# A change to a kernel

A Trainium2 kernel in raw Bass. Each change is traced through the code before it is run; then its result is given, and at the end why.

## The inputs

From the reference program:

~~~python
kernel_name = 'mk_adaln_d1_jaxref_r4_d2d41f'
~~~

The reference program's inputs, by name, type and shape:

~~~text
L0_attn_X: float32 [4, 512, 512]
L0_attn_W_in: float32 [512, 1536]
L0_attn_b_in: float32 [1536]
L0_attn_W_out: float32 [512, 512]
L0_attn_b_out: float32 [512]
L0_attn_gamma: float32 [512]
L0_attn_beta: float32 [512]
L0_ffn_W_up: float32 [512, 512]
L0_ffn_W_down: float32 [512, 512]
L0_ffn_W_gate: float32 [8, 512]
L0_ffn_W_expert: float32 [512, 512]
L0_c: float32 [4, 512]
L0_wmod: float32 [512, 3072]
~~~

## The kernel

This version passes the check below. Parts that the changes do not touch are left out, as marked.

~~~python
import concourse.bass as bass
from concourse import mybir
from contextlib import ExitStack
P = 128
B, S, D = 4, 512, 512
NT = S // P
NC = D // P
ROT = D // 4
NE = 8
NCOMP = 6
EPS = 1e-5
MIN_GATE = 0.25
IDENTITY_WEIGHT = 0.5
COL_GAMMA, COL_BETA, COL_BQ, COL_C, COL_WG = 0, NC, 2 * NC, 3 * NC, 3 * NC + NC * B
COLS = COL_WG + NC * NE
WK, WV, WQ, WO = range(4)
WUP, WEXP, WDOWN = WK, WV, WQ
X_PAIR, Y_PAIR = (0, 1), (2, 3)
Q_BANKS = (4, 5, 2, 3)
O_BANKS = (4, 5, 2, 3)
U_BANKS = (4, 5)
E_BANKS = (0, 1, 2, 3)
D_BANKS = (4, 5)
T_BANKS = (6, 7)
SUM_BANK = 6
SMALL_BANK = 7
def build(nc, X, cols, ident, rot, w, wmod, brow, out):
    f32 = mybir.dt.float32
    f32r = mybir.dt.float32r
    ALU = mybir.AluOpType
    ACT = mybir.ActivationFunctionType
# ... lines 32 to 35 left out
    ROW_CA, ROW_SA, ROW_GA, ROW_GB = range(4)
    mod_rows = nc.dram_tensor("mod_rows", (4, B, D), f32, kind="Internal").ap()
    ctx = ExitStack()
    with ctx:
        def sb(name, shape, dt=f32):
            return ctx.enter_context(nc.sbuf_tensor(name, shape, dt))
        def sem(name):
            return ctx.enter_context(nc.semaphore(name))
# ... lines 44 to 110 left out
        ps = ctx.enter_context(nc.psum_tensor("ps", [P, 8, 512], f32))
# ... lines 112 to 155 left out
        kv_ps, kb_s, kv_sb = sem("kv_ps"), sem("kb_s"), sem("kv_sb")
        nsq_s, rnm_s, wgt_s = sem("nsq_s"), sem("rnm_s"), sem("wgt_s")
        kprod, kcross, krot, kacc = (sem(n) for n in ("kprod", "kcross", "krot", "kacc"))
        a_ps, a_sb, ab_sb = sem("a_ps"), sem("a_sb"), sem("ab_sb")
# ... lines 160 to 172 left out
        def wait(eng, s, v):
            if v > 0:
                eng.wait_ge(s, v)
        def tok(b, t):
            return slice((b * NT + t) * D, (b * NT + t + 1) * D)
        def x_slot(b):
            return xs[:, b * NT * D:(b + 1) * NT * D]
        def h_row_of(g, t):
            return hb[:, g % 2, t, :]
        def kv_pair(b, t):
            return Y_PAIR if t == 2 or (b == 0 and t == 0) else X_PAIR
        def before_on_pair(b, t):
            n = b * NT + t
            while n > 0:
                n -= 1
                if kv_pair(n // NT, n % NT) == kv_pair(b, t):
                    return n
            return None
        N_CONST = 3 * 16
        HALF = D // 2
        LAST_PARTS = [(0, slice(0, D), 4), (1, slice(0, D), 5), (2, slice(0, D), 6), (3, slice(0, HALF), 7), (3, slice(HALF, D), 4)]
        W_ORDER = (WK, WV, WQ, WO, WUP, WEXP, WDOWN)
# ... lines 195 to 224 left out
            def load_x(b):
                sp.wait_ge(x_in, b * 16)
                sp.dma_start(x_slot(b).rearrange("p (t d) -> p t d", t=NT), x_batch[b]).then_inc(x_in, 16)
            def load_modulation(b):
                sp.wait_ge(h1_s, b * NT)
                sp.dma_start(ca_bc[:], mod_rows[ROW_CA, b:b + 1, :].to_broadcast([P, D])).then_inc(ca_in, 16)
                sp.dma_start(sa_bc[:], mod_rows[ROW_SA, b:b + 1, :].to_broadcast([P, D])).then_inc(ca_in, 16)
            def load_gate_b(b):
                sp.wait_ge(x2_dve, b * 2 + 2)
                sp.wait_ge(x2_pool, b * 2 + 2)
                sp.dma_start(gate_bc[:, b * D:(b + 1) * D],
                             mod_rows[ROW_GB, b:b + 1, :].to_broadcast([P, D])).then_inc(gb_in[b], 16)
# ... lines 237 to 268 left out
        def _(pool):
            def power(dst, src, n, s):
                nc.gpsimd.tensor_tensor(dst, src, expo[:, 0:n], ALU.pow).then_inc(s, 1)
            def rstd_x(g):
                pool.wait_ge(xve_s, g + 1)
                power(xrs[:], xve[:], NT, xrs_s)
            def rstd_h(g, t0, n):
                pool.wait_ge(hve_s, g * NT + t0 + n)
                wait(pool, z_s, g * NT)
                nc.gpsimd.tensor_tensor(hrs[:, t0:t0 + n], hve[:, t0:t0 + n], expo[:, 0:n], ALU.pow).then_inc(hrs_s, n)
            def low_part(i, hi_ready, counts, s):
                for k in range(NC):
                    pool.wait_ge(hi_ready, counts[k])
                    nc.gpsimd.tensor_tensor(w_lo[:, W_ORDER[i], k, :], w_raw[i][:, k * D:(k + 1) * D],
                                            w_hi[:, W_ORDER[i], k, :].bitcast(f32), ALU.subtract).then_inc(s, 1)
            def weight(b, t):
                n = b * NT + t
                pool.wait_ge(nsq_s, n * 2 + 2)
                wait(pool, wgt_s, n - 1)
                power(rnm[:, t % 2, :], nsq[:, t % 2, :], 2, rnm_s)
                pool.wait_ge(rnm_s, n + 1)
                wait(pool, kacc, n - 1)
                nc.gpsimd.tensor_tensor(wgt[:, t % 2:t % 2 + 1], rnm[:, t % 2, 0:1], rnm[:, t % 2, 1:2],
                                        ALU.mult).then_inc(wgt_s, 1)
            def x2_out(b, t):
                pool.wait_ge(o_y, b * NT + t + 1)
                h = h_row_of(b, t)
                nc.gpsimd.tensor_tensor(h, h, gate_bc[:, b * D:(b + 1) * D], ALU.mult).then_inc(og_pool, 1)
                pool.wait_ge(og_pool, b * 2 + t - 1)
                nc.gpsimd.tensor_tensor(xs[:, tok(b, t)], xs[:, tok(b, t)], h, ALU.add).then_inc(x2_pool, 1)
            def base(g, t):
                pool.wait_ge(z_s, g * NT + t + 1)
                h = h_row_of(g, t)
                nc.gpsimd.tensor_tensor(h, h, bo_bc[:], ALU.add).then_inc(base_s, 1)
            def scale_rows(g, t):
                pool.wait_ge(xn_s, g * NT + t + 1)
                if g >= 2:
                    pool.wait_ge(x2_dve if t < 2 else x2_pool, (g - 2) * 2 + t % 2 + 1)
                if t == 0:
                    pool.wait_ge(ca_in, g * 32)
                nc.gpsimd.tensor_tensor(h_row_of(g, t), z[:, t, :], ca_bc[:], ALU.mult).then_inc(scaled_s, 1)
            def attention(b):
# ... lines 311 to 313 left out
                if b == 0:
# ... lines 315 to 324 left out
                    rstd_x(2)
                else:
                    if b < B - 1:
                        scale_rows(b + 1, 0)
# ... lines 329 to 340 left out
                    weight(b, 2)
                    weight(b, 3)
                pool.wait_ge(afold, b * 3 + 3)
                if b == 0:
                    pool.wait_ge(const_in, N_CONST)
                    pool.wait_ge(wlo_out, NC)
                    for t in range(NT):
                        base(0, t)
                if b < B - 1:
                    for t in range(NT):
                        base(b + 1, t)
                else:
                    low_part(5, whi, (3,) * NC, wlo_expert)
            pool.wait_ge(cst, 4)
            rstd_x(0)
            rstd_h(0, 0, 2)
            rstd_h(0, 2, 2)
            low_part(0, whi_k, (1, 2, 3, 4), wlo_k)
            low_part(2, whi, (1,) * NC, wlo_q)
            for b in range(B):
                attention(b)
            rstd_h(B + 1, 0, NT)
            x2_out(B - 1, 2)
            x2_out(B - 1, 3)
            low_part(6, whi, (5,) * NC, wlo_down)
            for g in range(B + 2, 2 * B):
                rstd_h(g, 0, NT)
        @block.scalar
        def _(act):
            def split_hi(i):
                act.wait_ge(w_in[i], 16)
                if i in (4, 5):
                    act.wait_ge(kv_ps, B * NT)
                if i == 6:
                    act.wait_ge(q_ps, B * NC)
                nc.scalar.activation(w_hi[:, W_ORDER[i]].rearrange("p k n -> p (k n)"), w_raw[i], ACT.Copy).then_inc(whi, 1)
            def norm_sums(b, t):
                n = b * NT + t
                wait(act, rnm_s, n - 1)
                k_rows, v_rows = ps[:, kv_pair(b, t)[0], :], v_sb[:, t % 2, :]
                for i, (src, ready) in enumerate(((k_rows, kb_s), (v_rows, kv_sb))):
                    act.wait_ge(ready, n + 1)
                    wait(act, nsq_s, n * 2 + i)
                    nc.scalar.activation(sqj[:], src, ACT.Square,
                                         accum_out=nsq[:, t % 2, i:i + 1]).then_inc(nsq_s, 1)
            def split_hi_k(k):
                act.wait_ge(wkv_in[k][0], 16)
                nc.scalar.activation(w_hi[:, WK, k, :], w_raw[0][:, k * D:(k + 1) * D], ACT.Copy).then_inc(whi_k, 1)
            def x_sums(g):
                act.wait_ge(x_in, g * 16 + 16)
                for t in range(NT):
                    wait(act, xsum_s, (g - 2) * 2 * NT + t)
                    nc.scalar.activation(xjunk[:], xs[:, tok(g, t)], ACT.Identity,
                                         accum_out=xsum[:, t:t + 1]).then_inc(xsum_s, 1)
            def x_squares(g):
                act.wait_ge(xmn_s, g - 1)
                for t in range(NT):
                    act.wait_ge(xsum_s, (g - 2) * 2 * NT + NT + t)
                    nc.scalar.activation(xjunk[:], xs[:, tok(g, t)], ACT.Square, bias=xmn[:, t:t + 1],
                                         accum_out=xss[:, t:t + 1]).then_inc(xsum_s, 1)
            def normalise_x(g):
                wait(act, t_ps, g * NC)
                act.wait_ge(xnm_s, g + 1)
                for t in range(NT):
                    nc.scalar.activation(z[:, t, :], xs[:, tok(g, t)], ACT.Identity, bias=xnm[:, t:t + 1],
                                         scale=xrs[:, t:t + 1]).then_inc(xn_s, 1)
            def normalise(g, t0, n):
                act.wait_ge(hnm_s, g * NT + t0 + n)
                if t0 == 0:
                    wait(act, t_ps, g * NC)
                for t in range(t0, t0 + n):
                    src = h_row_of(g, t) if g < B else xs[:, tok(g - B, t)]
                    nc.scalar.activation(z[:, t, :], src, ACT.Identity, bias=hnm[:, t:t + 1],
                                         scale=hrs[:, t:t + 1]).then_inc(z_s, 1)
            def t_evac(g, c):
                n = g * NC + c
                act.wait_ge(t_ps, n + 1)
                whole = ps[:, T_BANKS[c % 2], :]
                if g >= B:
                    j = (g - B) * NC + c
                    scale, bias = cb_col[:, j:j + 1], sb_col[:, j:j + 1]
                else:
                    scale, bias = col[:, COL_GAMMA + c:COL_GAMMA + c + 1], col[:, COL_BETA + c:COL_BETA + c + 1]
                nc.scalar.activation(whole, whole, ACT.Identity, bias=bias, scale=scale).then_inc(t_full, 1)
                act.wait_ge(t_full, n + 1)
                nc.scalar.activation(t_hi[:, g % 2, c, :], whole, ACT.Copy).then_inc(t_his, 1)
            def q_evac(b, c):
                n = b * NC + c
                act.wait_ge(q_ps, n + 1)
                if c == 0:
                    act.wait_ge(ab_sb, b + 1)
                whole = ps[:, Q_BANKS[c], :]
                nc.scalar.activation(whole, whole, ACT.Identity,
                                     bias=ab_col[:, c:c + 1], scale=a_col[:, c:c + 1]).then_inc(q_full, 1)
                act.wait_ge(q_full, n + 1)
                nc.scalar.activation(g_hi[:, c, :], whole, ACT.Copy).then_inc(q_his, 1)
            def u_evac(b, c):
                act.wait_ge(u_ps, b * NC + c + 1)
                nc.scalar.activation(g_hi[:, c, :], ps[:, U_BANKS[c % 2], :], ACT.Relu).then_inc(u_his, 1)
            def e_evac(b, t):
                act.wait_ge(e_ps, b * NT + t + 1)
                if t == 0:
                    act.wait_ge(rsum_s, b + 1)
                if b == B - 1 and t >= 2:
                    act.wait_ge(eg_s, 2 * (t - 2) + 2)
                else:
                    wait(act, d_y, (b * NT + t - 2) * 2 + 1)
                nc.scalar.activation(es[:, t % 2, :], ps[:, E_BANKS[t], :], ACT.Copy,
                                     scale=rsum[:, t:t + 1]).then_inc(es_s, 1)
            def attention(b):
                if b > 0:
                    for c in range(NC):
                        q_evac(b - 1, c)
                norm_sums(b, 0)
                if b == 0:
                    normalise_x(1)
                elif b + 2 < B:
                    x_sums(b + 2)
                    x_squares(b + 2)
                norm_sums(b, 1)
                if b == 0:
                    split_hi(3)
                    x_sums(2)
                    x_squares(2)
                elif b < B - 1:
                    normalise(b + 1, 0, 2)
                norm_sums(b, 2)
                if b == 0:
                    normalise(1, 0, 2)
                    normalise(1, 2, 2)
                elif b < B - 1:
                    normalise(b + 1, 2, 2)
                else:
                    normalise(B, 0, NT)
                norm_sums(b, 3)
                if b == B - 1:
                    split_hi(5)
                for c in range(NC):
                    t_evac(b + 1, c)
                if b + 2 < B:
                    normalise_x(b + 2)
            act.wait_ge(col_in, 16)
            nc.scalar.activation(sc_t[:, 0, :], col[:, COL_C:COL_C + NC * B], ACT.Exp, scale=-1.0).then_inc(c_exp, 1)
            nc.scalar.activation(wg_r[:, :, 0:NE], col[:, COL_WG:COLS].rearrange("p (k e) -> p k e", k=NC),
                                 ACT.Copy).then_inc(wg_hi_s, 1)
            normalise_x(0)
            normalise(0, 0, 2)
            normalise(0, 2, 2)
            act.wait_ge(mod_ps, 5)
            nc.scalar.activation(gate_abs, ps[0:B, 4:6, :], ACT.Abs, scale=2.0).then_inc(g2_s, 1)
            for c in range(NC):
                split_hi_k(c)
                t_evac(0, c)
            split_hi(2)
            act.wait_ge(mod_sb, 6)
            for b in range(B):
                attention(b)
            def ffn(b):
                last = b == B - 1
                act.wait_ge(lg_ps, b + 1)
                nc.scalar.activation(lgt, ps[0:2 * NE, SMALL_BANK, :], ACT.Copy).then_inc(lg_t, 1)
                for c in range(NC):
                    u_evac(b, c)
                    if c == 1:
                        act.wait_ge(top_s, b * 5 + 5)
                        nc.scalar.activation(tex[:], tdif[:], ACT.Exp).then_inc(ex_s, 1)
                if not last:
                    normalise(b + B + 1, 0, NT)
                for c in range(NC):
                    if not last:
                        t_evac(b + B + 1, c)
                    if c % 2 or last:
                        e_evac(b, c // 2 if not last else c)
                if not last:
                    e_evac(b, 2)
                    e_evac(b, 3)
            split_hi(4)
            for c in range(NC):
                q_evac(B - 1, c)
            split_hi(6)
            for b in range(B):
                ffn(b)
        @block.vector
        def _(dve):
            v = nc.vector
            def split_lo(i):
                dve.wait_ge(whi, 4)
                r = W_ORDER[i]
                v.tensor_tensor(w_lo[:, r].rearrange("p k n -> p (k n)"), w_raw[i],
                                w_hi[:, r].rearrange("p k n -> p (k n)").bitcast(f32), ALU.subtract).then_inc(wlo, 1)
            def split_lo_out(k):
                dve.wait_ge(whi, 2)
                v.tensor_tensor(w_lo[:, WO, k, :], w_raw[3][:, k * D:(k + 1) * D],
                                w_hi[:, WO, k, :].bitcast(f32), ALU.subtract).then_inc(wlo_out, 1)
            def x_stats(g):
                dve.wait_ge(x_in, g * 16 + 16)
                for t in range(NT):
                    v.bn_stats(xst[:, t, :], xs[:, tok(g, t)]).then_inc(xst_s, 1)
            def x_aggr(g):
                for t in range(NT):
                    dve.wait_ge(xst_s, g * NT + t + 1)
                    v.bn_aggr(xmv[:, t, :], xst[:, t, :]).then_inc(xmv_s, 1)
                dve.wait_ge(xmv_s, g * NT + NT)
                v.tensor_scalar(xve[:], xmv[:, :, 1], EPS, None, ALU.add).then_inc(xve_s, 1)
            def x_mean(g):
                dve.wait_ge(xsum_s, (g - 2) * 2 * NT + NT)
                v.tensor_scalar(xmn[:], xsum[:], -1.0 / D, None, ALU.mult).then_inc(xmn_s, 1)
            def x_var(g):
                dve.wait_ge(xsum_s, (g - 1) * 2 * NT)
                v.tensor_scalar(xve[:], xss[:], 1.0 / D, EPS, ALU.mult, ALU.add).then_inc(xve_s, 1)
            def x_shift(g):
                dve.wait_ge(xrs_s, g + 1)
                wait(dve, xn_s, g * NT)
                if g < 2:
                    v.scalar_tensor_tensor(xnm[:], xmv[:, :, 0], -1.0, xrs[:], ALU.mult, ALU.mult).then_inc(xnm_s, 1)
                else:
                    dve.wait_ge(xmn_s, g - 1)
                    v.tensor_tensor(xnm[:], xmn[:], xrs[:], ALU.mult).then_inc(xnm_s, 1)
            def h_row(g, t):
                n = g * NT + t
                h = h_row_of(g, t)
                if g == 0:
                    dve.wait_ge(scaled0_s, t + 1)
                    v.tensor_tensor(h, h, ps[:, 3, :], ALU.add).then_inc(h1_s, 1)
                else:
                    dve.wait_ge(scaled_s, n + 1 - NT)
                    if t == 0:
                        dve.wait_ge(ca_in, g * 32)
                    v.tensor_tensor(h, h, sa_bc[:], ALU.add).then_inc(h1_s, 1)
            def h_stats(g, t):
                dve.wait_ge(h1_s, g * NT + t + 1)
                v.bn_stats(hst[:, t, :], h_row_of(g, t)).then_inc(hst_s, 1)
            def x2_rows(g, t):
                if t == 0:
                    dve.wait_ge(x2_dve, (g - B + 1) * 2)
                    dve.wait_ge(x2_pool, (g - B + 1) * 2)
                v.bn_stats(hst[:, t, :], xs[:, tok(g - B, t)]).then_inc(hst_s, 1)
            def h_aggr(g, t0, n):
                for t in range(t0, t0 + n):
                    dve.wait_ge(hst_s, g * NT + t + 1)
                    v.bn_aggr(hmv[:, t, :], hst[:, t, :]).then_inc(hmv_s, 1)
                dve.wait_ge(hmv_s, g * NT + t0 + n)
                v.tensor_scalar(hve[:, t0:t0 + n], hmv[:, t0:t0 + n, 1], EPS, None, ALU.add).then_inc(hve_s, n)
            def h_shift(g, t0, n):
                dve.wait_ge(hrs_s, g * NT + t0 + n)
                v.scalar_tensor_tensor(hnm[:, t0:t0 + n], hmv[:, t0:t0 + n, 0], -1.0, hrs[:, t0:t0 + n],
                                       ALU.mult, ALU.mult).then_inc(hnm_s, n)
            def t_split(g, c):
                dve.wait_ge(t_his, g * NC + c + 1)
                v.tensor_tensor(t_lo[:, g % 2, c, :], ps[:, T_BANKS[c % 2], :], t_hi[:, g % 2, c, :].bitcast(f32),
                                ALU.subtract).then_inc(t_los, 1)
            def kv_rows(b, t):
                n = b * NT + t
                k_bank, v_bank = kv_pair(b, t)
                dve.wait_ge(kv_ps, n + 1)
                v.tensor_tensor(ps[:, k_bank, :], ps[:, k_bank, :], bkv_bc[:, 0, :], ALU.add).then_inc(kb_s, 1)
                wait(dve, nsq_s, (n - 1) * 2)
                v.tensor_tensor(v_sb[:, t % 2, :], ps[:, v_bank, :], bkv_bc[:, 1, :], ALU.add).then_inc(kv_sb, 1)
            def kv_products(b, t):
                n = b * NT + t
                k, val = ps[:, kv_pair(b, t)[0], :], v_sb[:, t % 2, :]
                dve.wait_ge(kv_sb, n + 1)
                dve.wait_ge(nsq_s, n * 2 + 1)
                v.tensor_tensor(cross[:, 0:ROT], k[:, 0:ROT], val[:, ROT:2 * ROT], ALU.mult).then_inc(kcross, 1)
                v.tensor_tensor(cross[:, ROT:2 * ROT], k[:, ROT:2 * ROT], val[:, 0:ROT], ALU.mult).then_inc(kcross, 1)
                wait(dve, kacc, n)
                v.tensor_tensor(prod[:, 0:D], k, val, ALU.mult).then_inc(kprod, 1)
                dve.wait_ge(kcross, n * 2 + 2)
                v.tensor_tensor(prod[:, D + ROT:D + 2 * ROT], cross[:, 0:ROT], cross[:, ROT:2 * ROT],
                                ALU.add).then_inc(krot, 1)
                dve.wait_ge(kprod, n + 1)
                v.tensor_tensor(prod[:, D:D + ROT], prod[:, 0:ROT], prod[:, ROT:2 * ROT], ALU.subtract).then_inc(krot, 1)
                dve.wait_ge(krot, n * 3 + 2)
                v.tensor_tensor(prod[:, D:D + 2 * ROT], prod[:, D:D + 2 * ROT], rot_sb[:, t, :],
                                ALU.mult).then_inc(krot, 1)
            def kv_sum(b, t):
                n = b * NT + t
                dve.wait_ge(krot, n * 3 + 3)
                dve.wait_ge(wgt_s, n + 1)
                if t == 0:
                    wait(dve, a_ps, b)
                    v.tensor_scalar(acc[:], prod[:], wgt[:, 0:1], None, ALU.mult).then_inc(kacc, 1)
                else:
                    dve.wait_ge(kacc, n)
                    v.scalar_tensor_tensor(acc[:], prod[:], wgt[:, t % 2:t % 2 + 1], acc[:],
                                           ALU.mult, ALU.add).then_inc(kacc, 1)
            def a_pairs(b):
                dve.wait_ge(kacc, b * NT + NT)
                blocks = acc[:].rearrange("p (g i r) -> p g i r", g=3, i=2)
                v.tensor_tensor(fold, blocks[:, 0:3:2, 0, :], blocks[:, 0:3:2, 1, :], ALU.add).then_inc(afold, 1)
                dve.wait_ge(afold, b * 3 + 1)
                v.tensor_tensor(pair[:, 0, :], fold[:, 0, :], fold[:, 1, :], ALU.add).then_inc(afold, 1)
                v.tensor_tensor(pair[:, 1, :], fold[:, 0, :], fold[:, 1, :], ALU.subtract).then_inc(afold, 1)
            def a_evac(b):
                dve.wait_ge(a_ps, b + 1)
                v.tensor_scalar(a_col[:], ps[:, SUM_BANK, 0:NC], 1.0 - IDENTITY_WEIGHT, IDENTITY_WEIGHT,
                                ALU.mult, ALU.add).then_inc(a_sb, 1)
                dve.wait_ge(a_sb, b + 1)
                v.tensor_tensor(ab_col[:], a_col[:], col[:, COL_BQ:COL_BQ + NC], ALU.mult).then_inc(ab_sb, 1)
            def q_split(b, c):
                dve.wait_ge(q_his, b * NC + c + 1)
                v.tensor_tensor(g_lo[:, c, :], ps[:, Q_BANKS[c], :], g_hi[:, c, :].bitcast(f32),
                                ALU.subtract).then_inc(q_los, 1)
            def o_evac(b, t):
                n = b * NT + t
                dve.wait_ge(o_ps, n + 1)
                dve.wait_ge(base_s, n + 1)
                h = h_row_of(b, t)
                v.tensor_tensor(h, ps[:, O_BANKS[t], :], h, ALU.add).then_inc(o_y, 1)
            def x2_out(b, t):
                dve.wait_ge(o_y, b * NT + t + 1)
                h = h_row_of(b, t)
                v.tensor_tensor(h, h, gate_bc[:, b * D:(b + 1) * D], ALU.mult).then_inc(og_dve, 1)
                dve.wait_ge(og_dve, b * 2 + t + 1)
                v.tensor_tensor(xs[:, tok(b, t)], xs[:, tok(b, t)], h, ALU.add).then_inc(x2_dve, 1)
            def finish_rows(b):
                o_evac(b, 0)
                o_evac(b, 1)
                x2_out(b, 0)
                o_evac(b, 2)
                x2_out(b, 1)
                o_evac(b, 3)
            def attention(b):
                if b > 0:
                    a_evac(b - 1)
                    for c in range(NC):
                        q_split(b - 1, c)
                if b == 0:
                    x_stats(1)
                    x_aggr(1)
                    dve.wait_ge(const_in, N_CONST)
                    dve.wait_ge(row_out, 32)
                kv_rows(b, 0)
                if b == 0:
                    x_shift(1)
                kv_products(b, 0)
                if b > 0:
                    finish_rows(b - 1)
                    if b + 2 < B:
                        x_mean(b + 2)
                kv_sum(b, 0)
                if 0 < b < B - 1:
                    h_row(b + 1, 0)
                    h_row(b + 1, 1)
                elif b == B - 1:
                    for t in range(NT):
                        x2_rows(B, t)
                    h_aggr(B, 0, NT)
                kv_rows(b, 1)
                if b > 0 and b + 2 < B:
                    x_var(b + 2)
                kv_products(b, 1)
                if 0 < b < B - 1:
                    h_stats(b + 1, 0)
                    h_stats(b + 1, 1)
                    h_row(b + 1, 2)
                    h_row(b + 1, 3)
                    h_stats(b + 1, 2)
                    h_stats(b + 1, 3)
                    h_aggr(b + 1, 0, NT)
                elif b == 0:
                    h_row(1, 0)
                    h_row(1, 1)
                    h_stats(1, 0)
                    h_stats(1, 1)
                    h_aggr(1, 0, 2)
                    x_mean(2)
                else:
                    h_shift(B, 0, NT)
                kv_sum(b, 1)
                if 0 < b < B - 1:
                    h_shift(b + 1, 0, NT)
                kv_rows(b, 2)
                if b == 0:
                    h_shift(1, 0, 2)
                    h_row(1, 2)
                    h_row(1, 3)
                    h_stats(1, 2)
                    h_stats(1, 3)
                    h_aggr(1, 2, 2)
                kv_products(b, 2)
                if b == 0:
                    h_shift(1, 2, 2)
                if b + 2 < B and b > 0:
                    x_shift(b + 2)
                kv_sum(b, 2)
                kv_rows(b, 3)
                kv_products(b, 3)
# ... lines 729 to 760 left out
            def scale_row0(t):
                dve.wait_ge(bc_ps, 1)
                dve.wait_ge(xn_s, t + 1)
                v.tensor_tensor(h_row_of(0, t), z[:, t, :], ps[:, 2, :], ALU.mult).then_inc(scaled0_s, 1)
# ... lines 765 to 784 left out
            def split_v(k):
                raw, hi = w_raw[1][:, k * D:(k + 1) * D], w_hi[:, WV, k, :]
                dve.wait_ge(wkv_in[k][1], 16)
                v.tensor_copy(hi, raw).then_inc(whi_v, 1)
                dve.wait_ge(whi_v, k + 1)
                v.tensor_tensor(w_lo[:, WV, k, :], raw, hi.bitcast(f32), ALU.subtract).then_inc(wlo_v, 1)
# ... lines 791 to 800 left out
            t_split(0, 1)
            for c in range(2, NC):
                split_v(c)
                t_split(0, c)
            for b in range(B):
                attention(b)
                if b == 0:
                    dve.wait_ge(ga_in, B * 16)
            def routing(b):
                dve.wait_ge(lg_ps2, b + 1)
                v.tensor_copy(lg2[:], ps[:, SMALL_BANK, 0:NT * 2 * NE].rearrange("p (t e) -> p t e", t=NT)).then_inc(lg_s, 1)
                dve.wait_ge(lg_s, b * 2 + 1)
                v.tensor_tensor(lg[:], lg2[:, :, 0:NE], lg2[:, :, NE:2 * NE], ALU.add).then_inc(lg_s, 1)
                dve.wait_ge(lg_s, b * 2 + 2)
                for t in range(NT):
                    v.max(top8[:, t, :], lg[:, t, :]).then_inc(top_s, 1)
                dve.wait_ge(top_s, b * 5 + 4)
                v.tensor_tensor(tdif[:], top8[:, :, 0:2], top8[:, :, 0:1].to_broadcast([P, NT, 2]),
                                ALU.subtract).then_inc(top_s, 1)
            def routing_sum(b):
                dve.wait_ge(ex_s, b + 1)
                v.tensor_tensor(tsum[:], tex[:, :, 0], tex[:, :, 1], ALU.add).then_inc(lg_sum, 1)
                dve.wait_ge(lg_sum, b * 3 + 1)
                v.reciprocal(trec[:], tsum[:]).then_inc(lg_sum, 1)
                dve.wait_ge(lg_sum, b * 3 + 2)
                v.tensor_tensor(trw[:], tex[:], trec[:].rearrange("p (t o) -> p t o", o=1).to_broadcast([P, NT, 2]),
                                ALU.mult).then_inc(lg_sum, 1)
                dve.wait_ge(lg_sum, b * 3 + 3)
                v.tensor_tensor(rsum[:], trw[:, :, 0], trw[:, :, 1], ALU.add).then_inc(rsum_s, 1)
            def u_split(b, c):
                dve.wait_ge(u_his, b * NC + c + 1)
                v.scalar_tensor_tensor(g_lo[:, c, :], ps[:, U_BANKS[c % 2], :], 0.0, g_hi[:, c, :].bitcast(f32),
                                       ALU.max, ALU.subtract).then_inc(u_los, 1)
            def add_experts(t):
                n = (B - 1) * NT + t
                e, x = es[:, t % 2, :], xs[:, tok(B - 1, t)]
                dve.wait_ge(es_s, n + 1)
                v.tensor_tensor(e, e, gate_bc[:, (B - 1) * D:], ALU.mult).then_inc(eg_s, 1)
                dve.wait_ge(eg_s, 2 * t + 1)
                v.tensor_tensor(x, x, e, ALU.add).then_inc(eg_s, 1)
            def d_evac_last(i):
                t, part, bank = LAST_PARTS[i]
                y, x = hb[:, 0, t, part], xs[:, tok(B - 1, t)][:, part]
                dve.wait_ge(d_ps, (B - 1) * NT + i + 1)
                v.tensor_tensor(y, ps[:, bank, part], gate_bc[:, (B - 1) * D:][:, part], ALU.mult).then_inc(d_y, 1)
                dve.wait_ge(d_y, (B - 1) * NT * 2 + i + 1)
                v.tensor_tensor(x, x, y, ALU.add).then_inc(last_out, 1)
            def d_evac(b, t):
                n = b * NT + t
                y = hb[:, 0, t, :]
                dve.wait_ge(d_ps, n + 1)
                dve.wait_ge(es_s, n + 1)
                v.tensor_tensor(y, ps[:, D_BANKS[t % 2], :], es[:, t % 2, :], ALU.add).then_inc(d_y, 1)
                dve.wait_ge(d_y, n * 2 + 1)
                v.tensor_tensor(y, y, gate_bc[:, b * D:(b + 1) * D], ALU.mult).then_inc(d_y, 1)
                dve.wait_ge(d_y, n * 2 + 2)
                v.tensor_tensor(xs[:, tok(b, t)], xs[:, tok(b, t)], y, ALU.add).then_inc(out_s, 1)
            def ffn(b):
                last = b == B - 1
                for c in range(NC):
                    u_split(b, c)
                    if c == 0:
                        routing(b)
                    if 0 < b < B - 1:
                        x2_rows(b + B + 1, c)
                    if c == 1:
                        routing_sum(b)
                if 0 < b < B - 1:
                    h_aggr(b + B + 1, 0, NT)
                    h_shift(b + B + 1, 0, NT)
                dve.wait_ge(gb_in[b], 16)
                for c in range(NC):
                    if not last:
                        t_split(b + B + 1, c)
                        if c % 2:
                            d_evac(b, c // 2)
                    else:
                        add_experts(c)
                if not last:
                    d_evac(b, 2)
                    d_evac(b, 3)
                else:
                    for i in range(len(LAST_PARTS)):
                        d_evac_last(i)
            a_evac(B - 1)
            for c in range(NC):
                q_split(B - 1, c)
            split_lo(4)
            for t in range(NT):
                x2_rows(B + 1, t)
            h_aggr(B + 1, 0, NT)
            finish_rows(B - 1)
            h_shift(B + 1, 0, NT)
            for b in range(B):
                ffn(b)
        @block.tensor
        def _(pe):
            mm = nc.tensor.matmul
            def three(dst, l_hi, l_lo, r_hi, r_lo, start, stop):
                mm(dst, l_hi, r_hi, start=start, stop=False)
                mm(dst, l_hi, r_lo, start=False, stop=False)
                return mm(dst, l_lo, r_hi, start=False, stop=stop)
            def mod_row(bank, src, sems):
                for k in range(NC):
                    pe.wait_ge(sems[k % len(sems)], 16)
                    last = mm(ps[0:B, bank, :], sc[:, k * B:(k + 1) * B], src[:, k * D:(k + 1) * D],
                              start=(k == 0), stop=(k == NC - 1))
                last.then_inc(mod_ps, 1)
            def mod_col(bank, src, s):
                pe.wait_ge(s, 16)
                for c in range(NC):
                    for k in range(NC):
                        last = mm(ps[:, bank, c * B:(c + 1) * B], src[:, k * D + c * P:k * D + (c + 1) * P],
                                  sc[:, k * B:(k + 1) * B], start=(k == 0), stop=(k == NC - 1))
                last.then_inc(mod_ps, 1)
            def transposes(g, c):
                if c == 0:
                    pe.wait_ge(z_s, g * NT + NT)
                wait(pe, t_los, g * NC + c - 1)
                for t in range(NT):
                    last = nc.tensor.transpose(ps[:, T_BANKS[c % 2], t * P:(t + 1) * P], z[:, t, c * P:(c + 1) * P], idn[:])
                last.then_inc(t_ps, 1)
            def kv_tile(b, t):
                prior = before_on_pair(b, t)
                if prior is not None:
                    pe.wait_ge(kv_sb, prior + 1)
                    pe.wait_ge(kprod, prior + 1)
                if b > 0 and t == 2:
                    pe.wait_ge(o_y, (b - 1) * NT + NT)
                banks = kv_pair(b, t)
                for k in range(NC):
                    if t == 0:
                        pe.wait_ge(t_los, b * NC + k + 1)
                    lo, hi = t_lo[:, b % 2, k, t * P:(t + 1) * P], t_hi[:, b % 2, k, t * P:(t + 1) * P]
                    for bank, r, split in zip(banks, (WK, WV), (wlo_k, wlo_v)):
                        if t == 0:
                            pe.wait_ge(split, k + 1)
                        last = three(ps[:, bank, :], hi, lo, w_hi[:, r, k, :], w_lo[:, r, k, :], k == 0, k == NC - 1)
                last.then_inc(kv_ps, 1)
            def feature_chunk(g, bank, r, c, s):
                for k in range(NC):
                    last = three(ps[:, bank, :], w_hi[:, r, k, c * P:(c + 1) * P], w_lo[:, r, k, c * P:(c + 1) * P],
                                 t_hi[:, g % 2, k, :], t_lo[:, g % 2, k, :], k == 0, k == NC - 1)
                last.then_inc(s, 1)
            def a_sums(b):
                pe.wait_ge(afold, b * 3 + 3)
                pe.wait_ge(t_los, (b + 1) * NC + 3)
                a = ps[:, SUM_BANK, :]
                mm(a[:, 0:1], pair[:, 0, :], half[:, 1:2], start=True, stop=True)
                mm(a[:, 1:2], pair[:, 1, :], half[:, 1:2], start=True, stop=True)
                mm(a[:, 2:3], acc[:, 2 * P:3 * P], half[:, 0:1], start=True, stop=True)
                mm(a[:, 3:4], acc[:, 3 * P:4 * P], half[:, 0:1], start=True, stop=True).then_inc(a_ps, 1)
            def out_rows_of(b):
                for t in range(NT):
                    for k in range(NC):
                        if t == 0:
                            pe.wait_ge(q_los, b * NC + k + 1)
                            pe.wait_ge(wlo_out, k + 1)
                        done = three(ps[:, O_BANKS[t], :], g_hi[:, k, t * P:(t + 1) * P], g_lo[:, k, t * P:(t + 1) * P],
                                     w_hi[:, WO, k, :], w_lo[:, WO, k, :], k == 0, k == NC - 1)
                    done.then_inc(o_ps, 1)
            def attention(b):
                kv_tile(b, 0)
                if b > 0:
                    out_rows_of(b - 1)
                for t in range(1, NT):
                    kv_tile(b, t)
                for c in range(NC):
                    if b == 0 and c == 0:
                        pe.wait_ge(wlo_q, NC)
                    if c < 2:
                        wait(pe, o_y, (b - 1) * NT + c + 1)
                    else:
                        pe.wait_ge(kv_sb, b * NT + 3)
                        pe.wait_ge(kprod, b * NT + 3)
                    feature_chunk(b, Q_BANKS[c], WQ, c, q_ps)
                    if c == 1:
                        transposes(b + 1, 0)
                        transposes(b + 1, 1)
                    if c == 2:
                        transposes(b + 1, 2)
                        transposes(b + 1, 3)
                a_sums(b)
            pe.wait_ge(c_steps, 3)
            mod_row(0, x_slot(2), ca_w)
            mod_row(1, x_slot(3), sa_w)
            for i in range(2):
                pe.wait_ge(mod_sb, i + 1)
                mm(ps[:, 2 + i, :], ones, rows[0:1, i, :], start=True, stop=True).then_inc(bc_ps, 1)
            mod_row(4, x_slot(1), wm_in[2:3])
            mod_col(0, gate_bc[:], wm_in[4])
            mod_row(5, x_slot(2), wm_in[5:6])
            pe.wait_ge(ident_in, 16)
            transposes(0, 0)
            transposes(0, 1)
            mod_col(1, x_slot(3), wm_in[3])
            transposes(0, 2)
            transposes(0, 3)
            pe.wait_ge(mod_sb, 6)
            for b in range(B):
                attention(b)
            def expert_rows(b, t):
                for k in range(NC):
                    if b == 0 and t == 0:
                        pe.wait_ge(wlo_expert, k + 1)
                    done = three(ps[:, E_BANKS[t], :], t_hi[:, b % 2, k, t * P:(t + 1) * P], t_lo[:, b % 2, k, t * P:(t + 1) * P],
                                 w_hi[:, WEXP, k, :], w_lo[:, WEXP, k, :], k == 0, k == NC - 1)
                done.then_inc(e_ps, 1)
            def ffn(b):
                last = b == B - 1
                pe.wait_ge(t_los, (b + B) * NC + NC)
                for k in range(NC):
                    mm(ps[0:2 * NE, SMALL_BANK, :], wg_r[:, k, :], t_hi[:, b % 2, k, :], start=(k == 0), stop=False)
                    done = mm(ps[0:NE, SMALL_BANK, :], wg_r[:, k, 0:NE], t_lo[:, b % 2, k, :], start=False, stop=(k == NC - 1))
                done.then_inc(lg_ps, 1)
                if b == 0:
                    expert_rows(0, 0)
                    expert_rows(0, 1)
                    out_rows_of(B - 1)
                pe.wait_ge(wlo, 1)
                for c in range(NC):
                    if c < 2:
                        if b == 0:
                            pe.wait_ge(o_y, (B - 1) * NT + c + 1)
                        wait(pe, d_y, (b * NT + c - 2) * 2 + 1)
                    else:
                        pe.wait_ge(u_los, b * NC + c - 1)
                    feature_chunk(b, U_BANKS[c % 2], WUP, c, u_ps)
                    if c == 0:
                        pe.wait_ge(lg_t, b + 1)
                        for t in range(NT):
                            done = nc.tensor.transpose(ps[:, SMALL_BANK, t * 2 * NE:(t + 1) * 2 * NE],
                                                       lgt[:, t * P:(t + 1) * P], idn[0:2 * NE, 0:2 * NE])
                        done.then_inc(lg_ps2, 1)
                if b == 0:
                    pe.wait_ge(o_y, B * NT)
                for t in range(2 if b == 0 else 0, NT):
                    expert_rows(b, t)
                if not last:
                    pe.wait_ge(lg_s, b * 2 + 1)
                    transposes(b + B + 1, 0)
                    transposes(b + B + 1, 1)
                whole = [(t, slice(0, D), D_BANKS[t % 2]) for t in range(NT)]
                for i, (t, part, bank) in enumerate(LAST_PARTS if last else whole):
                    if i < 2:
                        pe.wait_ge(u_los, b * NC + NC)
                        pe.wait_ge(wlo_down, NC)
                    elif not last:
                        pe.wait_ge(d_y, (b * NT + t - 2) * 2 + 1)
                    elif i == 4:
                        pe.wait_ge(d_y, b * NT * 2 + 1)
                    for k in range(NC):
                        done = three(ps[:, bank, part], g_hi[:, k, t * P:(t + 1) * P], g_lo[:, k, t * P:(t + 1) * P],
                                     w_hi[:, WDOWN, k, part], w_lo[:, WDOWN, k, part], k == 0, k == NC - 1)
                    done.then_inc(d_ps, 1)
                    if t == 0 and not last:
                        transposes(b + B + 1, 2)
                        transposes(b + B + 1, 3)
            for b in range(B):
                ffn(b)
def layout(inputs):
    import numpy as np
    a = {k: np.asarray(v) for k, v in inputs.items()}
    half_rot = D // 4
    perm = np.concatenate([np.arange(0, 2 * half_rot, 2), np.arange(1, 2 * half_rot, 2), np.arange(2 * half_rot, D)])
    def chunks(m):
        return np.ascontiguousarray(m.reshape(NC, P, -1).transpose(1, 0, 2).reshape(P, -1))
    w_in = a["L0_attn_W_in"].reshape(D, 3, D)[:, :, perm]
    b_in = a["L0_attn_b_in"].reshape(3, D)[:, perm]
    w = [w_in[:, 1], w_in[:, 2], w_in[:, 0], a["L0_attn_W_out"][perm, :],
         a["L0_ffn_W_up"].T, a["L0_ffn_W_expert"], a["L0_ffn_W_down"].T]
    wmod = a["L0_wmod"].reshape(D, NCOMP, D)
    cols = [chunks(v.reshape(D, 1)) for v in (a["L0_attn_gamma"], a["L0_attn_beta"], b_in[0])]
    cols += [chunks(a["L0_c"].T), chunks(a["L0_ffn_W_gate"].T)]
    rot_dim = D // 2
    inv = (1.0 / 10000.0 ** (np.arange(0, rot_dim, 2, dtype=np.float32) / np.float32(rot_dim))).astype(np.float32)
    ang = (np.arange(S, dtype=np.float32)[:, None] * inv[None, :]).astype(np.float64)
    rot = np.concatenate([np.cos(2 * ang), -np.sin(2 * ang)], axis=1).astype(np.float32)
    return {
        "X": np.ascontiguousarray(a["L0_attn_X"]),
        "cols": np.ascontiguousarray(np.concatenate(cols, axis=1)),
        "ident": np.eye(P, dtype=np.float32),
        "rot": np.ascontiguousarray(rot.reshape(NT, P, -1).transpose(1, 0, 2)),
        "w": np.stack([chunks(m) for m in w]),
        "wmod": np.stack([chunks(wmod[:, i]) for i in range(NCOMP)]),
        "brow": np.ascontiguousarray(np.concatenate([b_in[1], b_in[2], a["L0_attn_b_out"]])[None, :]),
    }
def kernel(**inputs):
    import numpy as np
    import concourse.bacc as bacc
    from concourse.bass_utils import run_bass_kernel_spmd
    arrays = layout(inputs)
    nc = bacc.Bacc("TRN2", target_bir_lowering=False, num_devices=1, dynamic_dma_scratch_size=1024)
    args = {k: nc.dram_tensor(f"in_{k}", v.shape, mybir.dt.from_np(v.dtype), kind="ExternalInput").ap()
            for k, v in arrays.items()}
    out = nc.dram_tensor("out_0", (B, S, D), mybir.dt.float32, kind="ExternalOutput").ap()
    build(nc, **args, out=out)
    r = run_bass_kernel_spmd(nc, [{f"in_{k}": v for k, v in arrays.items()}], core_ids=[0])
    return r.results[0]["out_0"]
~~~

## The check

Each version is built for the chip and then run in the instruction-level simulator with its race detector on. The run must end, and the outputs must be finite and agree with the reference within bounds. A version can fail by a data race, a semaphore race, a deadlock, NaN or inf, wrong values, a read of memory that it has not written, or a refusal by the build. The simulator fills memory that was never written with NaN and refuses most reads of bytes that still belong to an earlier tile.

## Change 1, to the kernel above

~~~diff
--- before.py
+++ after.py
@@ -463,14 +463,12 @@
                     x_sums(2)
                     x_squares(2)
                 elif b < B - 1:
-                    normalise(b + 1, 0, 2)
+                    normalise(b + 1, 0, NT)
                 norm_sums(b, 2)
                 if b == 0:
                     normalise(1, 0, 2)
                     normalise(1, 2, 2)
-                elif b < B - 1:
-                    normalise(b + 1, 2, 2)
-                else:
+                elif b == B - 1:
                     normalise(B, 0, NT)
                 norm_sums(b, 3)
                 if b == B - 1:
@@ -600,7 +598,6 @@
                 n = b * NT + t
                 k, val = ps[:, kv_pair(b, t)[0], :], v_sb[:, t % 2, :]
                 dve.wait_ge(kv_sb, n + 1)
-                dve.wait_ge(nsq_s, n * 2 + 1)
                 v.tensor_tensor(cross[:, 0:ROT], k[:, 0:ROT], val[:, ROT:2 * ROT], ALU.mult).then_inc(kcross, 1)
                 v.tensor_tensor(cross[:, ROT:2 * ROT], k[:, ROT:2 * ROT], val[:, 0:ROT], ALU.mult).then_inc(kcross, 1)
                 wait(dve, kacc, n)
@@ -923,6 +920,7 @@
             def kv_tile(b, t):
                 prior = before_on_pair(b, t)
                 if prior is not None:
+                    pe.wait_ge(nsq_s, prior * 2 + 1)
                     pe.wait_ge(kv_sb, prior + 1)
                     pe.wait_ge(kprod, prior + 1)
                 if b > 0 and t == 2:
@@ -971,6 +969,7 @@
                     if c < 2:
                         wait(pe, o_y, (b - 1) * NT + c + 1)
                     else:
+                        pe.wait_ge(nsq_s, (b * NT + 2) * 2 + 1)
                         pe.wait_ge(kv_sb, b * NT + 3)
                         pe.wait_ge(kprod, b * NT + 3)
                     feature_chunk(b, Q_BANKS[c], WQ, c, q_ps)
~~~

### Trace

1. Hunks, in order.
 - ACT `attention`: for b = 1, 2, `normalise(b + 1, 0, NT)` now runs whole after `norm_sums(b, 1)`, and the second half after `norm_sums(b, 2)` goes. It touches z, hnm, hrs, z_s. b = B-1 keeps `normalise(B, 0, NT)`.
 - DVE `kv_products`: the wait on nsq_s for n*2+1 is removed. It touches the k bank (0 or 2), cross and prod.
 - PE `kv_tile`: a wait on nsq_s for prior*2+1 is added before the pair is rewritten.
 - PE `attention`, c >= 2: a wait on nsq_s for (b*NT+2)*2+1 is added before Q banks 2 and 3.

2. Does the merged normalise deadlock? Take b = 1, g = 2. It waits `hnm_s >= g*NT + 4` = 12; before, the first half waited for 10. The producer is `h_shift(2, 0, NT)`, one instruction with `.then_inc(hnm_s, n)`, n = 4, so hnm_s steps 8 to 12 at once and both thresholds are met together. That h_shift follows `kv_sum(1, 1)`, which needs wgt_s 6, so Pool needs nsq_s 12. ACT supplies that in `norm_sums(1, 1)`, ahead of the normalise. The Pool placement of rstd_h(2) is partly left out, but its position against these signals is not altered. No new cycle appears in the printed lines.

3. Are z rows 2 and 3 free earlier? `wait(act, t_ps, g * NC)` = 8 covers the transposes of g = 1 for all rows. Pool's `scale_rows` reads of z precede h_row, h_stats, h_aggr and so hnm_s 12. The hnm and hrs columns are all written by then. Closed for b = 1, and b = 2 is the same with 16 and t_ps 12.

4. Can the new PE waits hang? First trips: n = 0 is on Y, n = 1 on X, n = 2 on Y with prior 0, so nsq_s >= 1. n = 3 has prior 1, nsq_s >= 3. ACT issues `norm_sums(0, 0)` and `norm_sums(0, 1)` from kb_s and kv_sb of those tiles, with no need of the later tile. For b = 1, t = 0, prior is 3, threshold 7; `norm_sums(0, 3)` stands before the t_evacs and needs only kv tile 3. The Q wait at b = 0 is 5, from `norm_sums(0, 2)`; at b = 3 it is 29, from `norm_sums(3, 2)`. `normalise(B, 0, NT)` follows only after `norm_sums(3, 2)`, so 29 is reachable.

5. Is the PE write after ACT's read of the k bank still ordered? Formerly kprod carried it through the DVE wait. Now the direct waits carry it for kv tiles and for Q bank 2. Bank 0 after n = 15 is next written by `expert_rows(0, 0)`. PE first waits `t_los >= 20`, which comes through t_evac(4), issued on ACT's FIFO behind `norm_sums(3, 3)`. This closes too.

6. What else did the removed wait separate? In `norm_sums`, ACT reads `k_rows = ps[:, kv_pair(b, t)[0], :]` once `kb_s >= n + 1`. In `kv_products`, DVE reads the same `k` after only `kv_sb >= n + 1`. At n = 0: DVE adds bkv into bank 2 and raises kb_s to 1; ACT may start Square on bank 2. DVE adds bank 3 into v_sb and raises kv_sb to 1, then after x_shift(1) reads `k[:, 0:ROT]` from bank 2. Nothing makes DVE wait for nsq_s 1. x_shift(1) waits on xrs_s and xn_s, which come from earlier work, not from this Square.

7. Might another wait close it at a middle trip? n = 5: bank 0, X_PAIR. `kv_rows(1, 1)` waits `nsq_s >= 8` only, through n = 3. The Square of n = 5 raises nsq_s to 11. DVE goes on to cross and prod, with `wait(dve, kacc, 5)` tied to wgt_s 5, hence nsq_s 10, again below 11. At n = 15, kacc 15 implies nsq_s 30, while the Square on bank 0 makes 31. The two whole-partition reads remain unordered on each trip.

8. Does it matter, both being reads? The PSUM page of the Trainium skill says ScalarE and VectorE reads of one bank and quadrant at once raise PSUM_COLLISION, read against read included, with mostly wrong data in the readers. Values alone would not change in plain memory terms, so the fault is a bank conflict. The added PE waits order PE only.

9. Weighing: the normalise merge, the PE waits and the rewrite order hold. The unordered ACT Square and DVE multiplies on banks 0 and 2, present at n = 0 onward, are the only fault found. Forecast: the race detector reports a PSUM bank conflict; the residual doubt is whether it judges a pair of reads.

Verdict before the run: it fails with a data race (chance of passing: 27 in 100).

### Result

The version failed with a data race.

~~~text
PsumBankConflict: PSUM bank conflict (core 0): DVE READ(ps) and the earlier Activation READ(ps) both use PSUM bank 2, partitions 0-31, and nothing orders them: the earlier instruction is Activation instruction #25 and engine DVE is only synchronized with Activation instructions through #24.
Prior Instruction I-482 : ACT Activation wait:S[kb_s]>=1 out=[dt.bfloat16@sqj_set:[[512, 128], [1, 512]], dt.float32@nsq_set:[[4, 128], [1, 1]]] in=[dt.float32@ps_set+1024:[[4096, 128], [1, 512]], 0, 1, 0] func=ActivationFunctionType.Square  update:S[nsq_s]++1
Current Instruction I-1111 : DVE TensorTensor wait:S[kv_sb]>=1 out=[dt.float32@cross_set:[[256, 128], [1, 128]]] in=[dt.float32@ps_set+1024:[[4096, 128], [1, 128]], dt.float32@v_sb_set+128:[[1024, 128], [1, 128]]] op=AluOpType.mult  update:S[kcross]++1
~~~

## Why change 1 failed

Another version passed the same check. Against the failing version:

~~~diff
--- before.py
+++ after.py
@@ -463,12 +463,14 @@
                     x_sums(2)
                     x_squares(2)
                 elif b < B - 1:
-                    normalise(b + 1, 0, NT)
+                    normalise(b + 1, 0, 2)
                 norm_sums(b, 2)
                 if b == 0:
                     normalise(1, 0, 2)
                     normalise(1, 2, 2)
-                elif b == B - 1:
+                elif b < B - 1:
+                    normalise(b + 1, 2, 2)
+                else:
                     normalise(B, 0, NT)
                 norm_sums(b, 3)
                 if b == B - 1:
@@ -598,6 +600,7 @@
                 n = b * NT + t
                 k, val = ps[:, kv_pair(b, t)[0], :], v_sb[:, t % 2, :]
                 dve.wait_ge(kv_sb, n + 1)
+                dve.wait_ge(nsq_s, n * 2 + 1)
                 v.tensor_tensor(cross[:, 0:ROT], k[:, 0:ROT], val[:, ROT:2 * ROT], ALU.mult).then_inc(kcross, 1)
                 v.tensor_tensor(cross[:, ROT:2 * ROT], k[:, ROT:2 * ROT], val[:, 0:ROT], ALU.mult).then_inc(kcross, 1)
                 wait(dve, kacc, n)
@@ -920,7 +923,6 @@
             def kv_tile(b, t):
                 prior = before_on_pair(b, t)
                 if prior is not None:
-                    pe.wait_ge(nsq_s, prior * 2 + 1)
                     pe.wait_ge(kv_sb, prior + 1)
                     pe.wait_ge(kprod, prior + 1)
                 if b > 0 and t == 2:
@@ -969,16 +971,14 @@
                     if c < 2:
                         wait(pe, o_y, (b - 1) * NT + c + 1)
                     else:
-                        pe.wait_ge(nsq_s, (b * NT + 2) * 2 + 1)
                         pe.wait_ge(kv_sb, b * NT + 3)
                         pe.wait_ge(kprod, b * NT + 3)
                     feature_chunk(b, Q_BANKS[c], WQ, c, q_ps)
                     if c == 1:
                         transposes(b + 1, 0)
                         transposes(b + 1, 1)
-                    if c == 2:
-                        transposes(b + 1, 2)
-                        transposes(b + 1, 3)
+                    if c >= 2:
+                        transposes(b + 1, c)
                 a_sums(b)
             pe.wait_ge(c_steps, 3)
             mod_row(0, x_slot(2), ca_w)
~~~

The rule comes from the message and from the Trainium skill's PSUM page: ScalarE and VectorE may not use one PSUM bank and quadrant at the same time, even when both only read.

At n = 0, `kv_pair(0, 0)` is Y_PAIR, so `k` is bank 2. DVE adds the key bias and raises kb_s to 1, which releases ACT's Square of `k_rows` (I-482). DVE then fills v_sb and raises kv_sb to 1. With `dve.wait_ge(nsq_s, n * 2 + 1)` deleted, the first cross multiply (I-1111) waits only for kv_sb >= 1, DVE's own signal, so it may read bank 2 during the Square. The message says so: DVE is synchronized with Activation only through #24, and the Square is #25.

The added PE waits on nsq_s hold back PE rewrites only. The restored DVE wait for nsq_s >= 1 orders the pair and cures the fault. It also lets kprod again imply that the Square is done, which is why PE can drop its own waits.

A chip would be harmed: the page reports PSUM_COLLISION, status 1004 and mostly wrong data for colliding readers, ScalarE read with VectorE read included. This kernel on a chip is not run.

The trace in hindsight. The forecast was right. Steps 6 to 8 decided it; the message names bank 2 and the very pair of step 6. Step 4 is false in "needs only kv tile 3": `norm_sums(0, 3)` also has `wait(act, rnm_s, n - 1)`, a wait for rnm_s >= 2; it is still reachable. The other counts hold: 10 and 12, 7, 29, 20, and 10 against 11 and 30 against 31. Step 2 rested on partly left-out Pool lines, and so did step 6 for the source of xrs_s; the message confirms that nothing there orders the pair. The result settles step 9's doubt: two reads are judged a conflict. The absence of a hang and the merged normalise stay not run to the end, since the repair reverts both.

To carry over. When a cross-engine wait is moved from one reader of a PSUM bank to the bank's next writer, check whether it also kept two readers on ScalarE and VectorE apart, since two reads of one bank and quadrant collide too.
